# A change to a kernel

A Trainium2 kernel in raw Bass. Each change is traced through the code before it is run; then its result is given, and at the end why.

## The inputs

The reference program's inputs, by name, type and shape:

~~~text
L0_attn_x: float32 [2, 2048, 128]
L0_attn_W_in: float32 [642, 128]
L0_attn_conv_w: float32 [384, 1, 4]
L0_attn_conv_b: float32 [384]
L0_attn_A_log: float32 [2]
L0_attn_dt_bias: float32 [2]
L0_attn_D_skip: float32 [2]
L0_attn_W_out: float32 [128, 256]
L0_ffn_w_gate: float32 [128, 8]
L0_ffn_w_noise: float32 [128, 8]
L0_ffn_Wd: float32 [8, 128, 64]
L0_ffn_bd: float32 [8, 64]
L0_ffn_Wu: float32 [8, 64, 128]
L0_ffn_bu: float32 [8, 128]
L1_attn_W_q: float32 [128, 128]
L1_ffn_router_w: float32 [8, 128]
L1_ffn_w1: float32 [8, 512, 128]
L1_ffn_b1: float32 [8, 512]
L1_ffn_w2: float32 [8, 128, 512]
L1_ffn_b2: float32 [8, 128]
~~~

## The kernel

This version passes the check below. Parts that the changes do not touch are left out, as marked.

~~~python
from contextlib import ExitStack
import concourse.bass as bass
from concourse import mybir
F32 = mybir.dt.float32
F32R = mybir.dt.float32r
I32 = mybir.dt.int32
U32 = mybir.dt.uint32
ALU = mybir.AluOpType
ACT = mybir.ActivationFunctionType
AX = mybir.AxisListType
P = 128
TILE = 512
CH = TILE // P
NT = 8
NB = 2
NCHUNK = NT * CH
H = 2
N = 64
TAPS = 4
HIST = TAPS - 1
NE = 8
M0 = 4
FT = 4
EPS = 1e-5
SERIES = 9
T = NT // NB * TILE
TC = T // P
BLK = 512
NCAP = T // BLK
NBK = 2 * T // BLK + NE - 1
BIAS = FT + 1
ROW = P + 2
NROW = NE * NCAP + NBK - NE
C_ID, C_TRI, C_ONE, C_REV = 0, P, 2 * P, 3 * P
# ... lines 35 to 40 left out
class Steps:
    def __init__(self, sem, per):
        self.sem, self.per = sem, per
# ... lines 44 to 48 left out
    def wait(self, eng, back=0):
        eng.wait_ge(self.sem, self.base + self.k - back)
# ... lines 51 to 54 left out
    def end(self):
        assert self.k == self.per, (self.sem, self.k, self.per)
def weave(*parts):
    parts = list(parts)
    while parts:
        for p in list(parts):
            if next(p, parts) is parts:
                parts.remove(p)
def advance(part, n):
    for _ in range(n):
        next(part, None)
# ... lines 66 to 96 left out
POOL_ROUND = (
# ... lines 98 to 101 left out
    (),
    ((MOE, 11, 3), (SSD, 5, 1), (FRONT, 4, 0)),
    ((SSD, 6, 1), (FRONT, 5, 0)),
# ... lines 105 to 113 stand in the diff
        if i == 0:
            after_first()
def in_round(table, i, b, stages):
# ... lines 117 to 125 left out
def build_kernel(nc, x, xT, W_inT, conv_w, conv_b, A_log, dt_bias, D_skip, W_outT, w_gate, WdT, bd,
                 Wu, bu, Wq, router_wT, w1T, w2T, bias, const, sel, pad, out, wd, xs_d, ys_d):
    ctx = ExitStack()
    with ctx:
        def sb(name, shape, dt=F32):
            return ctx.enter_context(nc.sbuf_tensor(name, shape, dt))
        def bank(name):
            return ctx.enter_context(nc.psum_tensor(name, [P, 512], F32))
        def sem(name):
            return ctx.enter_context(nc.semaphore(name))
# ... lines 136 to 140 left out
        small_sb = sb("small_sb", [P, 3, H])
        Wout_sb = sb("Wout_sb", [P, H, P])
# ... lines 143 to 150 left out
        ident = const_sb[:, C_ID:C_ID + P]
# ... lines 152 to 176 left out
        BC = [sb(f"BC{b}", [P, TILE]) for b in range(NB)]
        xs = [sb(f"xs{b}", [P, H, TILE]) for b in range(NB)]
        z2 = [sb(f"z2{b}", [P, H, TILE]) for b in range(NB)]
# ... lines 180 to 182 left out
        E = sb("E", [P, H, CH, P])
        Cs = sb("Cs", [N, H, TILE])
        xdt = sb("xdt", [P, H, CH, P])
# ... lines 186 to 191 left out
        x1 = [sb(f"x1{b}", [P, CH, P]) for b in range(NB)]
        x1T = sb("x1T", [P, TILE])
        x1T_hi, x1T_lo = sb("x1T_hi", [P, TILE], F32R), sb("x1T_lo", [P, TILE], F32R)
        h0 = sb("h0", [P, M0, TILE])
# ... lines 196 to 201 left out
        stats = {k: (sb(f"bn{k}", [P, CH, 6]), sb(f"mv{k}", [P, CH, 2]), sb(f"rstd{k}", [P, CH]))
                 for k in ("ln1", "ln2", "ln4")}
        shift = {k: sb(f"shift{k}", [P, CH]) for k in ("ln1", "ln2", "ln4")}
# ... lines 205 to 223 left out
        pos = [sb(f"pos{b}", [P, 2, TC], U32) for b in range(NB)]
# ... lines 225 to 230 left out
        kb = [sb(f"kb{b}", [P, NBK]) for b in range(NB)]
        bmul = sb("bmul", [P, NBK, BIAS, NE])
        bsel = [sb(f"bsel{b}", [P, NBK, BIAS]) for b in range(NB)]
# ... lines 234 to 249 stand in the diff
        LATE = NT - 2
        s_first = sem("s_first")
        s_in0 = sem("s_in0")
# ... lines 253 to 276 left out
        s_state = Steps(sem("s_state"), 1 + CH * H)
        s_yd, s_yg = sem("s_yd"), sem("s_yg")
        s_ln = {k: (Steps(sem(f"s_{k}"), (2 * CH if k == "ln4" else 1) + CH + (CH - 1)),
                    sem(f"s_{k}v"), sem(f"s_{k}r")) for k in ("ln1", "ln2", "ln4")}
        s_norm = {k: sem(f"s_{k}n") for k in ("ln1", "ln2", "ln4")}
# ... lines 282 to 289 left out
        s_x2T, s_G = sem("s_x2T"), sem("s_G")
# ... lines 291 to 303 left out
        s_did0, s_did = sem("s_did0"), sem("s_did")
        s_xt, s_xehi, s_xelo = sem("s_xt"), sem("s_xehi"), sem("s_xelo")
        s_up, s_relu, s_hhi, s_hlo, s_down = (sem(n) for n in
# ... lines 307 to 314 stand in the diff
            pe.matmul(dst, a_hi, b_hi, start=start, stop=False)
            pe.matmul(dst, a_hi, b_lo, start=False, stop=False)
            return pe.matmul(dst, a_lo, b_hi, start=False, stop=stop)
        @block.sync
        def _(sp_):
# ... lines 320 to 337 left out
            def tile(t, b):
# ... lines 339 to 347 left out
                if t >= 1:
                    sp_.wait_ge(s_ln["ln1"][0].sem, s_ln["ln1"][0].per * (t - 1) + 1)
                sp_.dma_start(x_sb[:], x[:, CH * t:CH * (t + 1), :]).then_inc(s_x, 16)
            for t in range(NT):
                tile(t, t % NB)
                lo, hi = t % 4 * NROW // 4 * BLK, (t % 4 + 1) * NROW // 4 * BLK
# ... lines 354 to 371 stand in the diff
                              wd[bass.ds(e, 1), :, :].rearrange("o p q -> (o p) q")).then_inc(s_stage[n % 2], 16)
            def back(u):
                b, i = divmod(u, NT // NB)
# ... lines 375 to 401 stand in the diff
            bn, mv, _ = stats[k]
            if t >= 1:
                dve.wait_ge(s_ln[k][2], 4 * t)
# ... lines 405 to 409 left out
            for c in range(CH):
                st.wait(dve, back=CH - 1)
                ins = nc.vector.bn_aggr(mv[:, c, :], bn[:, c, :])
                if c == CH - 1:
                    ins.then_inc(s_ln[k][1], 1)
# ... lines 415 to 418 left out
        def ln_pool(pool, k, t):
            bn, mv, rstd = stats[k]
            L, r, per = nc.gpsimd, s_ln[k][2], 4
            pool.wait_ge(s_ln[k][1], t + 1)
            if t >= 1:
                pool.wait_ge(s_norm[k], t)
            L.tensor_scalar(rstd[:], mv[:, :, 1], EPS, None, ALU.add).then_inc(r, 1)
            L.tensor_scalar(shift[k][:], mv[:, :, 0], -1.0, None, ALU.mult).then_inc(r, 1)
            pool.wait_ge(r, per * t + 1)
            L.tensor_tensor(rstd[:], rstd[:], half[:], ALU.pow).then_inc(r, 1)
            pool.wait_ge(r, per * t + 3)
            L.tensor_tensor(shift[k][:], shift[k][:], rstd[:], ALU.mult).then_inc(r, 1)
        def ln_act(act, k, t, x):
            act.wait_ge(s_ln[k][2], 4 * (t + 1))
            for c in range(CH):
                ins = nc.scalar.activation(x[:, c, :], x[:, c, :], ACT.Identity,
                                           scale=stats[k][2][:, c:c + 1], bias=shift[k][:, c:c + 1])
            ins.then_inc(s_norm[k], 1)
# ... lines 437 to 484 left out
        def router_act(act, t):
            act.wait_ge(s_ra.sem, s_ra.per * t + 12)
# ... lines 487 to 587 left out
        def sorter_act(act, b):
            act.wait_ge(s_rb.sem, s_rb.per * b + R_EXP2)
            nc.scalar.activation(e2[:], dd[:], ACT.Exp).then_inc(s_rbexp, 1)
            act.wait_ge(s_rb.sem, s_rb.per * b + R_GZ)
            nc.scalar.activation(gz[:], gz[:], ACT.Exp).then_inc(s_rbexp, 1)
        @block.tensor
        def _(pe):
# ... lines 595 to 608 left out
            def ssd(t, b, k):
                if k < H:
# ... lines 611 to 616 left out
                    for c in range(CH):
                        mm = pe.transpose(ps4[3][:, c, :], xs[b][:, h, c * P:(c + 1) * P], ident)
                    mm.then_inc(s_ssd, 1)
# ... lines 620 to 623 left out
                    else:
                        if t >= 3:
                            pe.wait_ge(s_G, t - 2)
                        if t >= 1:
                            pe.wait_ge(s_state.sem, s_state.per * t)
                    pe.matmul(ps[(2, 5)[h]][:, :], ones, dAU[:, h, :, :], start=True, stop=True
                              ).then_inc(s_ssd, 1)
                elif k == 2:
                    pe.wait_ge(s_xdt, 2 * t + 2)
                    for c in range(CH):
                        mm = pe.transpose(ps4[3][:, c, 0:N], BC[b][0:N, c * P:(c + 1) * P],
                                          ident[0:N, 0:N])
                    mm.then_inc(s_ssd, 1)
                    pe.wait_ge(s_C0, 16 * (t + 1))
                    if t >= 1:
                        pe.wait_ge(s_ln["ln1"][0].sem, s_ln["ln1"][0].per * (t - 1) + LN_RES)
                    for c in range(CH):
                        q = slice(c * P, (c + 1) * P)
                        mm = pe.matmul(ps4[4][:, c, :], BC[b][0:N, q], C0[b][:, q], start=True, stop=True)
                    mm.then_inc(s_ssd, 1)
                elif k < 5:
# ... lines 645 to 648 left out
                    else:
                        pe.wait_ge(s_state.sem, s_state.per * t + 1 + CH)
                    for c in range(CH):
                        mm = pe.matmul(ps4[2][0:N, c, :], Bw[:, h, c, :], xdt[:, h, c, :],
                                       start=True, stop=True)
                    mm.then_inc(s_ssd, 1)
                elif k < 7:
# ... lines 656 to 658 left out
                    pe.wait_ge(s_state.sem, s_state.per * t + 1 + CH * (h + 1))
                    if h == 1:
                        pe.wait_ge(s_yd, 2 * t + 1)
                    else:
                        if t >= 1:
                            pe.wait_ge(s_yd, 2 * t)
                        if t >= 2:
                            pe.wait_ge(s_ln["ln2"][0].sem, s_ln["ln2"][0].per * (t - 2) + LN_RES)
# ... lines 667 to 669 left out
                    for c in range(CH):
                        mm = pe.matmul(ps4[5][:, c, :], state[:, h, c, :], Cs[:, h, c * P:(c + 1) * P],
                                       start=False, stop=c == CH - 1, skip_group_check=True)
                    mm.then_inc(s_ssd, 1)
                elif k == 7:
                    pe.wait_ge(s_yg, 2 * t + 2)
                    pe.wait_ge(s_M, 2 * t + 2)
                    if t >= 2:
                        pe.wait_ge(s_x2T, t - 1)
                    for c in range(CH):
                        for h in range(H):
                            mm = pe.matmul(ps4[4][:, c, :], yg[b][:, h, c * P:(c + 1) * P],
                                           Wout_sb[:, h, :], start=h == 0, stop=h == 1)
                    mm.then_inc(s_scan, 1)
            A, B, A4, B4 = ps[6], ps[7], ps4[6], ps4[7]
            def moe(t, b, k):
                if k == 1:
# ... lines 687 to 689 left out
                    for c in range(CH):
                        mm = pe.transpose(A4[:, c, :], x1[b][:, c, :], ident)
                    mm.then_inc(s_moe, 1)
                elif k == 2:
# ... lines 694 to 696 left out
                    for c in range(CH):
                        mm = pe.matmul(B[:, c * NE:(c + 1) * NE], x1T[:, c * P:(c + 1) * P], wgate_sb[:],
                                       start=True, stop=True)
                    mm.then_inc(s_moe, 1)
# ... lines 701 to 712 left out
                elif k == 6:
                    pe.wait_ge(s_ra.sem, s_ra.per * (t + 1))
                    pe.wait_ge(s_moeA, 6 * t + A_H2)
                    for c in range(CH):
                        mm = pe.transpose(A4[0:2 * NE, c, :], g16[:, c, :].bitcast(F32), ident)
                    mm.then_inc(s_moe, 1)
# ... lines 719 to 726 left out
                elif k in (9, 10):
# ... lines 728 to 730 left out
                    if t > LATE:
                        pe.wait_ge(s_x2T, t)
                    for c in (0, 1) if k == 9 else (2, 3):
# ... lines 734 to 737 left out
                        mm = pe.matmul(ps4[5][:, c, :], gT[:, q], bu_r[:, 1, :], start=False, stop=True)
                    if k == 10:
                        mm.then_inc(s_moeO, 1)
            def tail(t, b, k):
                if k == 1:
                    pe.wait_ge(s_norm["ln2"], t + 1)
                    pe.wait_ge(s_ln["ln1"][0].sem, s_ln["ln1"][0].per * min(t + 2, NT))
                    pe.wait_ge(s_M, 2 * min(t + 3, NT))
                    pe.wait_ge(s_state.sem, s_state.per * min(t + 3, NT))
                    if t < LATE:
                        for c in range(CH):
                            mm = pe.transpose(ps4[4][:, c, :], x2[:, c, :], ident)
                        mm.then_inc(s_tail, 1)
                    for c in range(CH):
                        mm = pe.matmul(ps[2 if t < LATE else 5][:, 0:P], x2[:, c, :], x2[:, c, :], start=c == 0,
                                       stop=c == CH - 1)
                    mm.then_inc(s_tail, 1)
                    if t >= LATE:
                        pe.wait_ge(s_G, t + 1)
                        for c in range(CH):
                            mm = pe.transpose(ps4[5][:, c, :], x2[:, c, :], ident)
                        mm.then_inc(s_tail, 1)
            def attention(b, bank, part):
                if part == 0:
                    pe.wait_ge(s_G, NT // NB * (b + 1))
                    pe.wait_ge(s_x2T, NT // NB * (b + 1))
# ... lines 764 to 774 left out
            def half(g, bank, lag):
                b, i = divmod(g, TC // 2)
# ... lines 777 to 780 left out
                for k in range(2):
                    c = 2 * i + k
                    u = NT // NB * b + c // CH
                    mm = pe.matmul(bank[:, k * (P + NE):(k + 1) * (P + NE)],
                                   x2T[:, u, (c % CH) * P:(c % CH + 1) * P], KR[b][:], start=True, stop=True)
                mm.then_inc(s_pre, 1)
            def ranks(b, bank):
                pe.wait_ge(s_rb.sem, s_rb.per * b + R_SUM)
# ... lines 789 to 795 left out
            def turn_x(n):
                pe.wait_ge(s_xg[n % 2], 16 * (n // 2 + 1))
                if n == 0:
                    pe.wait_ge(s_x2T, LATE)
                    pe.wait_ge(s_ln["ln1"][0].sem, s_ln["ln1"][0].per * NT)
# ... lines 801 to 821 stand in the diff
                if f == 0:
                    pe.wait_ge(s_xehi, n + 1)
                    pe.wait_ge(s_xelo, n + 1)
                    pe.wait_ge(s_stage[n % 2], 16 * (n // 2 + 1))
                if q == 0:
                    pe.wait_ge(s_rb.sem, s_rb.per)
                    pe.wait_ge(s_Bw, 2 * NT)
                if q >= RU:
                    pe.wait_ge(s_hhi, q + 1 - RU)
                r, st = slice(f * P, (f + 1) * P), stage[n % 2]
                mm3(pe, ps[up_bank[q % RU]][:, :], st[:, 0, r], st[:, 1, r], xe_hi[n % 2], xe_lo[n % 2]
                    ).then_inc(s_up, 1)
            def down(q):
                n, f = divmod(q, FT)
                pe.wait_ge(s_hhi, q + 1)
                if f == 0:
                    if n == 0:
                        pe.wait_ge(s_G, LATE)
                        pe.wait_ge(s_state.sem, s_state.per * NT)
# ... lines 841 to 844 left out
                r, st, i, dst = slice(f * P, (f + 1) * P), stage[n % 2], q % RH, ps[down_bank[n % 2]][:, :]
                pe.matmul(dst, st[:, 2, r], h1_hi[i], start=f == 0, stop=False)
# ... lines 847 to 864 stand in the diff
                    if q == QA + 1:
                        attention(1, ps[7], 1)
# ... lines 867 to 879 stand in the diff
                if i == NT and g < 4:
                    for k in (0, 1):
# ... lines 882 to 889 stand in the diff
                        f(*a)
                    ahead(i, g)
            def time_steps():
                pe.wait_ge(s_in0, 16 * 6)
                for n in range(NCHUNK):
                    mm = pe.matmul(ps[7][:, n * H:(n + 1) * H], xT_sb[:, n // CH, (n % CH) * P:(n % CH + 1) * P],
                                   Win_sb[:, 640:642], start=True, stop=True)
                mm.then_inc(s_p0["pe"], 1)
# ... lines 898 to 901 left out
                pe.matmul(ps[6][:, 0:H * NCHUNK], tri, flat, start=True, stop=True)
                pe.matmul(ps[5][:, 0:H * NCHUNK], ones, flat, start=True, stop=True).then_inc(s_p0["pe"], 1)
                pe.wait_ge(s_p0["act"], 4)
# ... lines 905 to 911 stand in the diff
            def split(t, b, k):
                if t == 1 and k == 0:
# ... lines 914 to 918 left out
                if t >= 1:
                    act.wait_ge(s_tap.sem, s_tap.per * t)
# ... lines 921 to 923 left out
            def front(t, b, k):
# ... lines 925 to 931 left out
                elif k < 5:
# ... lines 933 to 935 left out
                    S.activation(z2[b][:, k - 3, :], ps[(b + k) % 2][:, :], ACT.Tanh, scale=0.5
# ... lines 937 to 942 left out
                if 2 <= k < 5:
                    i = k - 2
                    act.wait_ge(s_tap.sem, s_tap.per * t + (TAPS - 1) * (i + 1))
# ... lines 946 to 957 left out
            def ssd(t, b, k):
                if k < H:
# ... lines 960 to 970 left out
                    S.activation(E[:, k, :, :], E[:, k, :, :], ACT.Exp, scale=-1.0).then_inc(s_exp, 1)
            A, B = ps[6], ps[7]
# ... lines 973 to 994 left out
            def tail(t, b, k):
                if k == 0:
                    ln_act(act, "ln2", t, x2)
                else:
                    act.wait_ge(s_tail, 2 * t + (1 if t < LATE else 2))
                    S.activation(x2T[:, t, :], ps[4 if t < LATE else 5][:, :], ACT.Copy).then_inc(s_x2T, 1)
# ... lines 1001 to 1007 left out
            def norm(g):
                b, i = divmod(g, TC // 2)
                act.wait_ge(s_ln3r, 4 * (g + 1))
                act.wait_ge(s_pev, g + 1)
                for k in range(2):
                    at = slice(2 * g + k, 2 * g + k + 1)
                    ins = S.activation(x3[b][:, 2 * i + k, 0:P], xp[:, g % 4, k, 0:P], ACT.Identity,
                                       scale=rstd3[:, at], bias=shift3[:, at])
                ins.then_inc(s_ln3n, 1)
            def split_x(n):
                act.wait_ge(s_xt, n + 1)
                if n == 0:
                    act.wait_ge(s_wst, 16 * NT)
                if n >= 2:
                    act.wait_ge(s_up, FT * (n - 1))
                S.activation(xe_hi[n % 2], ps[4][:, :], ACT.Copy).then_inc(s_xehi, 1)
            def out_y(n):
                b, j = divmod(n, NBK)
                act.wait_ge(s_down, FT * (n + 1))
                if n >= 2:
# ... lines 1028 to 1042 stand in the diff
                    if q >= RH:
                        act.wait_ge(s_hlo, q + 1 - RH)
                    S.activation(h1[q % RH], bank[:, :], ACT.Relu, bias=bsel[b][:, j, f:f + 1]
                                 ).then_inc(s_relu, 1)
                    if q >= RH:
# ... lines 1048 to 1069 stand in the diff
                        keep(2 * g + k, ps[k])
                if i == NT and 1 <= g < 5:
                    for k in (0, 1):
# ... lines 1073 to 1080 stand in the diff
                        f(*a)
                    ahead(i, g)
            def time_steps():
# ... lines 1084 to 1089 left out
                ps6v = ps[6][:, 0:H * NCHUNK].rearrange("p (n h) -> p n h", h=H)
                ps5v = ps[5][:, 0:H * NCHUNK].rearrange("p (n h) -> p n h", h=H)
# ... lines 1092 to 1094 left out
                S.activation(cols[:, :, :, K_REST], cols[:, :, :, K_REST], ACT.Exp).then_inc(s_p0["act"], 1)
                S.activation(cols[:, :, :, K_TOT], cols[:, :, :, K_TOT], ACT.Exp).then_inc(s_p0["act"], 1)
                act.wait_ge(s_in, 16 * 10)
# ... lines 1098 to 1104 stand in the diff
            p0 = Steps(s_p0chain, 0)
            p0.begin(0)
            def do(ins):
# ... lines 1108 to 1123 left out
            def taps(t, b, i):
# ... lines 1125 to 1129 left out
                for k in range(TAPS - 1):
                    if k:
                        s_tap.wait(dve)
                    s_tap.inc(V.scalar_tensor_tensor(out=a, in0=raw[:, i, k:k + TILE],
                                                     scalar=convw_sb[:, i, k:k + 1], in1=a,
                                                     op0=ALU.mult, op1=ALU.add))
# ... lines 1136 to 1138 left out
            def front(t, b, k):
                if 1 <= k < 4:
                    yield from taps(t, b, k - 1)
                if 3 <= k < 6:
# ... lines 1143 to 1145 left out
                    V.scalar_tensor_tensor(out=dst, in0=dst, scalar=1.0, in1=acc[:, i, :],
                                           op0=ALU.add, op1=ALU.mult).then_inc(s_conv, 1)
# ... lines 1148 to 1155 left out
            def ssd(t, b, k):
# ... lines 1157 to 1198 left out
                elif k < 7:
                    h = k - 5
                    dve.wait_ge(s_ssd, 10 * t + (S_Y0, S_Y1)[h])
                    V.scalar_tensor_tensor(out=yd[b][:, h, :], in0=xs[b][:, h, :],
                                           scalar=small_sb[:, 2, h:h + 1], in1=ps[5][:, :],
                                           op0=ALU.mult, op1=ALU.add).then_inc(s_yd, 1)
                    yield
                elif k == 8:
# ... lines 1207 to 1210 left out
                    if t >= 2:
                        dve.wait_ge(s_moe, 11 * (t - 2) + E_XT)
                        dve.wait_ge(s_ln["ln2"][0].sem, s_ln["ln2"][0].per * (t - 2) + LN_RES)
# ... lines 1214 to 1252 left out
            def tail(t, b, k):
                if k == 1:
                    dve.wait_ge(s_tail, 2 * t + (2 if t < LATE else 1))
                    V.tensor_tensor(G[t // (NT // NB)][:], G[t // (NT // NB)][:], ps[2 if t < LATE else 5][:, 0:P],
                                    ALU.add).then_inc(s_G, 1)
                    yield
            def attention(b, bank):
                dve.wait_ge(s_KIp, 2 * b + 1)
                V.tensor_tensor(KR[b][:, 0:P], bank[:, 0:P], ident, ALU.add)
                V.tensor_copy(Gr[:], bank[:, P:P + NE]).then_inc(s_Gr, 1)
                yield
            def attention2(b, bank):
                dve.wait_ge(s_KIp, 2 * b + 2)
                V.tensor_tensor(KR[b][:, P:P + NE], bank[:, P + NE:P + 2 * NE], rwc[:], ALU.add
                                ).then_inc(s_KI, 1)
                yield
            def stats3(g):
# ... lines 1270 to 1274 left out
                for k in range(2):
                    s_ln3.wait(dve, back=1)
# ... lines 1277 to 1291 left out
            def dest(n):
                b, j = divmod(n, NBK)
                dve.wait_ge(s_xg[n % 2], 16 * (n // 2 + 1))
# ... lines 1295 to 1306 stand in the diff
                dve.wait_ge(s_xt, n + 1)
                V.tensor_tensor(xe_lo[n % 2], ps[4][:, :], xe_hi[n % 2].bitcast(F32), ALU.subtract
                                ).then_inc(s_xelo, 1)
            def take_y(n):
                dve.wait_ge(s_yt, n + 1)
                if n >= RY:
# ... lines 1313 to 1319 stand in the diff
                for k in range(2):
                    at = slice(2 * g + k, 2 * g + k + 1)
                    ins = V.tensor_scalar(x3[b][:, 2 * i + k, 0:P], xp[:, g % 4, k, 0:P], rstd3[:, at], shift3[:, at],
                                          ALU.mult, ALU.add)
                ins.then_inc(s_ln3n, 1)
# ... lines 1325 to 1335 stand in the diff
                        if k == 1:
                            st.wait(dve, back=CH - 1)
                        st.inc(V.scalar_tensor_tensor(out=o[:, c, :], in0=y[:, k, c, :],
                                                      scalar=gate[b][:, k, at:at + 1],
                                                      in1=x3[b][:, at, 0:P] if k == 0 else o[:, c, :],
# ... lines 1341 to 1363 stand in the diff
                    if q == QA + 1:
                        weave(attention2(1, ps[7]))
                    if QA + 3 <= q < QA + 3 + TC // 2:
                        weave(stats3(TC // 2 + q - QA - 3))
                    if QA + 5 <= q < QA + 5 + TC // 2:
# ... lines 1369 to 1382 stand in the diff
                    yield from attention(0, ps[0])
                if (i, g) == (NT, 0):
# ... lines 1385 to 1388 left out
                if i == NT and 2 <= g < 6:
                    for k in (0, 1):
                        yield from logits3(2 * (g - 2) + k)
# ... lines 1392 to 1405 stand in the diff
                V.tensor_copy(sel_r[:], sel_sb)
                do(V.tensor_copy(bu_r[:, 0, :], bu_sb[:]))
# ... lines 1408 to 1412 left out
                raw_dt = ps[7][:, 0:H * NCHUNK].rearrange("p (n h) -> p n h", h=H)
                do(V.tensor_tensor(v_[:], raw_dt, small_sb[:, 1:2, :].to_broadcast([P, NCHUNK, H]), ALU.add))
# ... lines 1415 to 1417 left out
                do(V.tensor_scalar(s2[:], u_[:], 2.0, None, ALU.add))
# ... lines 1419 to 1422 left out
                for k in range(SERIES - 2, 0, -1):
                    do(V.scalar_tensor_tensor(out=q_[:], in0=q_[:], scalar=1.0 / (2 * k + 1), in1=s2[:],
                                              op0=ALU.add, op1=ALU.mult))
                do(V.tensor_scalar(q_[:], q_[:], 1.0, 2.0, ALU.add, ALU.mult))
                do(V.tensor_tensor(q_[:], q_[:], s_[:], ALU.mult))
                do(V.scalar_tensor_tensor(out=dtv[:], in0=v_[:], scalar=0.0, in1=q_[:], op0=ALU.max,
                                          op1=ALU.add))
                do(V.scalar_tensor_tensor(out=dA[:], in0=dtv[:], scalar=-1.0,
                                          in1=expA[:, :].unsqueeze(1).to_broadcast([P, NCHUNK, H]),
                                          op0=ALU.mult, op1=ALU.mult))
                dve.wait_ge(s_rwc, 1)
                V.scalar_tensor_tensor(out=rwc[:], in0=ps[4][:, 0:NE], scalar=-1.0 / P, in1=rw_sb[:],
                                       op0=ALU.mult, op1=ALU.add)
# ... lines 1436 to 1438 left out
                V.tensor_copy(cols[:, :, :, K_DA], dA[:]).then_inc(s_p0["dve"], 1)
                dve.wait_ge(s_prep, 1)
                dve.wait_ge(s_p0["act"], 4)
# ... lines 1442 to 1448 stand in the diff
        def _(pool):
            L = nc.gpsimd
            def split(t, b, k):
# ... lines 1452 to 1455 left out
                L.tensor_tensor(x_lo[b][:], xt, x_hi[b][:].bitcast(F32), ALU.subtract).then_inc(s_xlo, 1)
            def decays(t, b):
# ... lines 1458 to 1460 left out
                if t >= 2:
                    pool.wait_ge(s_exp, 2 * (t - 1))
                    pool.wait_ge(s_state.sem, s_state.per * (t - 1))
                L.tensor_copy(cur[b][:], cols[:, CH * t:CH * (t + 1), :, :]).then_inc(s_cur, 1)
                pool.wait_ge(s_cur, t + 1)
                for h in range(H):
                    if t >= 1:
                        pool.wait_ge(s_ssd, 10 * (t - 1) + (S_ROW0, S_ROW1)[h])
                    L.tensor_tensor(dAU[:, h, :, :], tri.unsqueeze(1).to_broadcast([P, CH, P]),
                                    cur[b][:, :, h, K_DA:K_DA + 1].to_broadcast([P, CH, P]), ALU.mult
                                    ).then_inc(s_dAU, 1)
            def parts(src, hi, lo, hisem, losem, n):
                L.tensor_copy(hi, src).then_inc(hisem, 1)
                pool.wait_ge(hisem, n)
                L.tensor_tensor(lo, src, hi.bitcast(F32), ALU.subtract).then_inc(losem, 1)
# ... lines 1476 to 1483 left out
            def ssd(t, b, k):
                if k < H:
                    h = k
                    pool.wait_ge(s_exp, 2 * t + h + 1)
                    L.affine_select(out=E[:, h, :, :], in_=E[:, h, :, :], compare_op=ALU.is_ge, fill=0.0,
# ... lines 1489 to 1491 left out
                    L.tensor_tensor(Cs[:, h, :], C0[b][:], Cs[:, h, :], ALU.mult).then_inc(s_Cs, 1)
                elif k in (5, 6):
# ... lines 1494 to 1496 left out
                    L.tensor_tensor(yg[b][:, h, :], yd[b][:, h, :], z2[b][:, h, :], ALU.mult
# ... lines 1498 to 1500 left out
            def moe(t, b, k):
                if k == 1:
# ... lines 1503 to 1505 left out
                    L.tensor_tensor(x1T_lo[:], x1T[:], x1T_hi[:].bitcast(F32), ALU.subtract
# ... lines 1507 to 1514 left out
            def norm3(g):
                at = slice(2 * g, 2 * g + 2)
                pool.wait_ge(s_ln3v, g + 1)
                L.tensor_scalar(rstd3[:, at], mv3[:, at, 1], EPS, None, ALU.add).then_inc(s_ln3r, 1)
                L.tensor_scalar(shift3[:, at], mv3[:, at, 0], -1.0, None, ALU.mult).then_inc(s_ln3r, 1)
                pool.wait_ge(s_ln3r, 4 * g + 1)
# ... lines 1521 to 1532 stand in the diff
                b = n // NBK
# ... lines 1534 to 1540 stand in the diff
                    for g in range(TC // 2):
                        if (QA + 4 + g) // FT == n:
# ... lines 1543 to 1552 stand in the diff
                for u in range(NT // NB, NT):
                    ln_pool(pool, "ln4", u)
            def ahead(i, g):
# ... lines 1556 to 1565 stand in the diff
                        f(*a)
                    ahead(i, g)
            rounds(round_, between)
            experts()
def layouts(i):
# ... lines 1571 to 1584 left out
    const[:, C_CAP:C_CAP + NE] = T * np.arange(NE) - 1
# ... lines 1586 to 1591 left out
    pad[:, P + 1] = T + np.arange(NROW * BLK)
    bias = np.concatenate([f["L1_ffn_b1"].reshape(NE, FT, P), f["L1_ffn_b2"].reshape(NE, 1, P)], 1)
# ... lines 1594 to 1620 left out
def kernel(**inputs):
# ... lines 1622 to 1627 left out
    for name, a in data.items():
        arrays[f"in_{name}"] = a
        args[name] = nc.dram_tensor(f"in_{name}", a.shape, mybir.dt.from_np(a.dtype), kind="ExternalInput").ap()
    args["out"] = nc.dram_tensor("out_x", (P, NCHUNK, P), F32, kind="ExternalOutput").ap()
    args["wd"] = nc.dram_tensor("w_split", (NE, P, 4 * TILE), F32).ap()
    args["xs_d"] = [nc.dram_tensor(f"x_sorted{b}", (NROW * BLK, ROW), F32).ap() for b in range(NB)]
    args["ys_d"] = [nc.dram_tensor(f"y_back{b}", (2 * T + NROW * BLK, P), F32).ap() for b in range(NB)]
# ... lines 1635 to 1638 left out
~~~

## The check

Each version is built for the chip and then run in the instruction-level simulator with its race detector on. The run must end, and the outputs must be finite and agree with the reference within bounds. A version can fail by a data race, a semaphore race, a deadlock, NaN or inf, wrong values, a read of memory that it has not written, or a refusal by the build. The simulator fills memory that was never written with NaN and refuses most reads of bytes that still belong to an earlier tile. The race detector takes semaphore waits and drains, with what follows from them, as order. Queue order serves between TensorE's matmuls and transposes, except in the row-tile case below; on another engine it does not order a compute instruction's write after an earlier compute instruction's read, whatever the distance. It also counts as data races, when nothing orders them, two engines on one PSUM bank and 32-partition quadrant, reads included; two matmuls from different row tiles of one tiling mode into one bank and quadrant; and two Pool instructions in which different Q7 cores both read or both write the same 16 partitions, the cores being counted from each operand's start partition. A wait on an engine's compute instruction covers its earlier compute instructions. Most reads of SBUF or PSUM bytes last written under another tensor's name are refused, padding included.

## Change 1, to the kernel above

~~~diff
--- before.py
+++ after.py
@@ -105,9 +105,8 @@
     ((FRONT, 6, 0),),
 )
 URGENT = ((MOE, 11), (SSD, 0), (SSD, 1), (SSD, 2), (SSD, 3), (SSD, 4), (SSD, 5), (SSD, 6), (TAIL, 1))
-QA = 10
+QA = 0
 QS = QA + 13
-HOOK = {(NT + 2, 1): 1, (NT + 2, 2): 1, (NT + 2, 3): 2, (NT + 2, 4): 2, (NT + 2, 5): 2, (NT + 2, 6): 2}
 def rounds(do, after_first):
     for i in range(NT + 3):
         do(i, i % 2)
@@ -234,16 +233,18 @@
         sched = [sb(f"sched{b}", [P, 2, NBK], I32) for b in range(NB)]
         xg = [sb(f"xg{b}", [P, CH, ROW]) for b in range(2)]
         stage = [sb(f"stage{b}", [P, 4, TILE], F32R) for b in range(2)]
-        RH, RU, RY, LAG = 4, 3, 4, 2
-        did, didf = [sb(f"did{b}", [P, CH], U32) for b in range(RY)], sb("didf", [P, CH])
+        RH, RU, RY, RD, LAG = 4, 3, 6, 8, 2
+        did, didf = [sb(f"did{b}", [P, CH], U32) for b in range(RD)], sb("didf", [P, CH])
         xe_hi, xe_lo = [wst[:, b, :] for b in range(2)], [wst[:, 2 + b, :] for b in range(2)]
         h1 = [acc[:, 0, :], acc[:, 1, :], raw[:, 0, 0:TILE], raw[:, 1, 0:TILE]]
         h1_hi = [x_hi[0][:], x_hi[1][:], Win_hi[:, 0:TILE], sb("h1_hi3", [P, TILE], F32R)[:]]
         h1_lo = [x_lo[0][:], x_lo[1][:], Win_lo[:, 0:TILE], sb("h1_lo3", [P, TILE], F32R)[:]]
         yT = [dAU[:, b, :, :].rearrange("p c q -> p (c q)") for b in range(2)]
-        ysb = [E[:, b, :, :] for b in range(2)] + [z2[0][:, h, :].rearrange("p (c q) -> p c q", c=CH) for h in range(H)]
-        yl = [v[:, :, :].rearrange("p k (c q) -> p k c q", c=CH) for v in xs]
-        o_sb = [xdt[:, b, :, :] for b in range(2)]
+        ysb = [E[:, b, :, :] for b in range(2)] + [v[:, h, :].rearrange("p (c q) -> p c q", c=CH)
+                                                 for v in z2 for h in range(H)]
+        yl = [v.rearrange("p k (c q) -> p k c q", c=CH) for v in
+              (xs[0][:, :, :], xs[1][:, :, :], h0[:, 0:2, :], h0[:, 2:4, :])]
+        o_sb = [xdt[:, b, :, :] for b in range(2)] + [v[:] for v in x1]
         ps = [bank(f"ps{i}") for i in range(8)]
         ps4 = [p[:, :].rearrange("p (c q) -> p c q", c=CH) for p in ps]
         up_bank, down_bank = (0, 1, 3), (2, 6)
@@ -307,8 +308,8 @@
                                               ("s_up", "s_relu", "s_hhi", "s_hlo", "s_down"))
         s_yT, s_yt, s_ysb = sem("s_yT"), sem("s_yt"), sem("s_ysb")
         s_ysc = [sem(f"s_ysc{b}") for b in range(RY)]
-        s_yl = [sem(f"s_yl{b}") for b in range(2)]
-        s_out = [sem(f"s_out{b}") for b in range(2)]
+        s_yl = [sem(f"s_yl{b}") for b in range(4)]
+        s_out = [sem(f"s_out{b}") for b in range(4)]
         block = ctx.enter_context(nc.Block())
         R_EXP2, R_GZ, R_SUM, R_POS, R_SCHED = 12, 13, 23, 29, 45
         def mm3(pe, dst, a_hi, a_lo, b_hi, b_lo, start=True, stop=True):
@@ -354,18 +355,20 @@
                 sp_.dma_start(xs_d[t // 4][lo:hi, :], pad[lo:hi, :]).then_inc(s_pad, 16)
             keep(NT - 1)
             sp_.wait_ge(s_wst, 16 * NT)
-            def load(n):
+            def load_x(n):
                 b, j = divmod(n, NBK)
                 if j == 0:
                     sp_.wait_ge(s_rb.sem, s_rb.per * b + R_SCHED)
                     sp_.wait_ge(s_scat, 16 * 2 * TC * (b + 1))
                 row = sp_.value_load(sched[b][0:1, 0, j:j + 1], min_val=0, max_val=NROW - 1)
-                e = sp_.value_load(sched[b][0:1, 1, j:j + 1], min_val=0, max_val=NE - 1)
                 if n >= 2:
                     sp_.wait_ge(s_xt, n - 1)
                     sp_.wait_ge(s_did, n - 1)
                 sp_.dma_start(xg[n % 2][:], xs_d[b].rearrange("(n p c) r -> n p c r", p=P, c=CH)[bass.ds(row, 1), :, :, :]
                               .rearrange("o p c r -> (o p) c r")).then_inc(s_xg[n % 2], 16)
+            def load_w(n):
+                b, j = divmod(n, NBK)
+                e = sp_.value_load(sched[b][0:1, 1, j:j + 1], min_val=0, max_val=NE - 1)
                 if n >= 2:
                     sp_.wait_ge(s_down, FT * (n - 1))
                 sp_.dma_start(stage[n % 2][:, :, :].rearrange("p k q -> p (k q)").bitcast(F32),
@@ -375,27 +378,36 @@
                 sp_.wait_ge(s_yg, 2 * NT)
                 for k in range(RY):
                     sp_.wait_ge(s_ysc[k], 16 * CH * (((b + 1) * NBK + RY - 1 - k) // RY))
-                if u >= 2:
-                    sp_.wait_ge(s_ln["ln4"][0].sem, s_ln["ln4"][0].per * (u - 2) + 2 * CH)
-                sp_.dma_start(yl[u % 2], ys_d[b][0:2 * T, :].rearrange("(s p c) q -> p s c q", s=2, p=P)
-                              [:, :, CH * i:CH * (i + 1), :]).then_inc(s_yl[u % 2], 16)
+                if u >= 4:
+                    sp_.wait_ge(s_ln["ln4"][0].sem, s_ln["ln4"][0].per * (u - 4) + 2 * CH)
+                sp_.dma_start(yl[u % 4], ys_d[b][0:2 * T, :].rearrange("(s p c) q -> p s c q", s=2, p=P)
+                              [:, :, CH * i:CH * (i + 1), :]).then_inc(s_yl[u % 4], 16)
             def store(u):
                 sp_.wait_ge(s_norm["ln4"], u + 1)
-                sp_.dma_start(out[:, CH * u:CH * (u + 1), :], o_sb[u % 2]).then_inc(s_out[u % 2], 16)
-            for n in range(NB * NBK):
-                load(n)
-                for u in range(NT // NB):
-                    if n == NBK + 4 + 2 * u:
-                        back(u)
-                    if n == NBK + 8 + 2 * u:
-                        store(u)
+                sp_.dma_start(out[:, CH * u:CH * (u + 1), :], o_sb[u % 4]).then_inc(s_out[u % 4], 16)
+            for b in range(NB):
+                last = NBK * (b + 1)
+                for n in range(NBK * b, last):
+                    if n % NBK == 0:
+                        load_x(n)
+                        load_x(n + 1)
+                        load_w(n)
+                    else:
+                        if n + 1 < last:
+                            load_x(n + 1)
+                        load_w(n)
+                    for u in range(NT // NB):
+                        if n == NBK + 6 + 2 * u:
+                            back(u)
+                        if n == NBK + 9 + 2 * u:
+                            store(u)
             for u in range(NT // NB, NT):
                 back(u)
-                if u > NT // NB:
-                    store(u - 1)
+            for u in range(NT // NB - 1, NT - 1):
+                store(u)
             store(NT - 1)
-            for k in range(2):
-                sp_.wait_ge(s_out[k], 16 * NT // 2)
+            for k in range(4):
+                sp_.wait_ge(s_out[k], 16 * NT // 4)
         LN_RES = 1
         def ln_stats(dve, k, t, src):
             st = s_ln[k][0]
@@ -801,21 +813,17 @@
                 else:
                     pe.wait_ge(s_xehi, n)
                     pe.wait_ge(s_xelo, n)
-                if n == 4:
-                    pe.wait_ge(s_ysb, 1)
                 for c in range(CH):
                     mm = pe.transpose(ps4[4][:, c, :], xg[n % 2][:, c, 0:P], ident)
                 mm.then_inc(s_xt, 1)
             def turn_y(n):
                 pe.wait_ge(s_yT, n + 1)
                 if n == 0:
-                    pe.wait_ge(s_xehi, 4)
-                    pe.wait_ge(s_xelo, 4)
+                    pe.wait_ge(s_x2T, NT)
                 else:
-                    pe.wait_ge(s_x2T, NT)
                     pe.wait_ge(s_ysb, n)
                 for c in range(CH):
-                    mm = pe.transpose(ps4[4 if n == 0 else 5][:, c, :], yT[n % 2][:, c * P:(c + 1) * P], ident)
+                    mm = pe.transpose(ps4[5][:, c, :], yT[n % 2][:, c * P:(c + 1) * P], ident)
                 mm.then_inc(s_yt, 1)
             def up(q):
                 n, f = divmod(q, FT)
@@ -847,18 +855,17 @@
                 pe.matmul(dst, st[:, 3, r], h1_hi[i], start=False, stop=False)
                 pe.wait_ge(s_hlo, q + 1)
                 pe.matmul(dst, st[:, 2, r], h1_lo[i], start=False, stop=f == FT - 1).then_inc(s_down, 1)
-            def experts():
-                last = NB * NBK * FT
-                turn_x(0)
-                turn_x(1)
-                up(0)
-                up(1)
-                yield
-                for q in range(last):
+            def experts(b):
+                first, last = NBK * FT * b, NBK * FT * (b + 1)
+                turn_x(NBK * b)
+                turn_x(NBK * b + 1)
+                up(first)
+                up(first + 1)
+                for q in range(first, last):
                     n, f = divmod(q, FT)
                     if q + LAG < last:
                         up(q + LAG)
-                    if f == 1 and n + 2 < NB * NBK:
+                    if f == 1 and n + 2 < NBK * (b + 1):
                         turn_x(n + 2)
                     if q == QA:
                         attention(1, ps[7], 0)
@@ -867,13 +874,11 @@
                     if QA + 2 <= q < QA + 2 + TC // 2:
                         half(TC // 2 + q - QA - 2, ps[7], 1)
                     down(q)
-                    if f == 2 and n >= 1:
+                    if f == 2 and n > NBK * b:
                         turn_y(n - 1)
                     if q == QS + 3:
                         ranks(1, ps[7])
-                    yield
-                turn_y(NB * NBK - 1)
-                yield
+                turn_y(NBK * (b + 1) - 1)
             def ahead(i, g):
                 if (i, g) in ((NT - 1, 6), (NT - 1, 7)):
                     attention(0, ps[0], g - 6)
@@ -882,8 +887,6 @@
                         half(2 * g + k, ps[k], 2)
                 if (i, g) == (NT, 7):
                     ranks(0, ps[0])
-                advance(expert, HOOK.get((i, g), 0))
-            expert = experts()
             def round_(i, b):
                 for g, calls in enumerate(in_round(PE_ROUND, i, b, (None, front, ssd, moe, tail))):
                     for f, *a in calls:
@@ -905,7 +908,8 @@
                 pe.wait_ge(s_prep, 1)
             pe.wait_ge(s_prep0, 1)
             rounds(round_, time_steps)
-            weave(expert)
+            for b in range(NB):
+                experts(b)
         @block.scalar
         def _(act):
             S = nc.scalar
@@ -1028,15 +1032,15 @@
                     act.wait_ge(s_yt, n - 1)
                 S.activation(yT[n % 2], ps[down_bank[n % 2]][:, :], ACT.Identity, bias=bsel[b][:, j, FT:FT + 1]
                              ).then_inc(s_yT, 1)
-            def experts():
-                split_x(0)
-                split_x(1)
-                yield
-                for q in range(NB * NBK * FT):
+            def experts(b):
+                first, last = NBK * FT * b, NBK * FT * (b + 1)
+                split_x(NBK * b)
+                split_x(NBK * b + 1)
+                for q in range(first, last):
                     n, f = divmod(q, FT)
-                    b, j = divmod(n, NBK)
+                    j = n - NBK * b
                     bank = ps[up_bank[q % RU]]
-                    if j == 0 and f == 0:
+                    if q == first:
                         act.wait_ge(s_rb.sem, s_rb.per * (b + 1))
                         act.wait_ge(s_conv, 3 * NT)
                     act.wait_ge(s_up, q + 1)
@@ -1048,22 +1052,20 @@
                         act.wait_ge(s_down, q + 1 - RH)
                     S.activation(h1_hi[q % RH], bank[:, :], ACT.Relu, bias=bsel[b][:, j, f:f + 1]
                                  ).then_inc(s_hhi, 1)
-                    if f == 0 and n >= 1:
+                    if f == 0 and j >= 1:
                         out_y(n - 1)
-                    if f == 2 and n + 2 < NB * NBK:
+                    if f == 2 and j + 2 < NBK:
                         split_x(n + 2)
                     if QA + 2 <= q < QA + 2 + TC // 2:
                         keep(TC // 2 + q - QA - 2, ps[7])
                     if q == QS + 1:
                         sorter_act(act, 1)
-                    u, at = divmod(n - NBK - 6, 2)
+                    u, at = divmod(n - NBK - 8, 2)
                     if 0 <= u < NT // NB and at == 0 and f == 2:
-                        ln_act(act, "ln4", u, o_sb[u % 2])
-                    yield
-                out_y(NB * NBK - 1)
-                for u in range(NT // NB, NT):
-                    ln_act(act, "ln4", u, o_sb[u % 2])
-                yield
+                        ln_act(act, "ln4", u, o_sb[u % 4])
+                out_y(NBK * (b + 1) - 1)
+                if b == 1:
+                    ln_act(act, "ln4", NT // NB - 1, o_sb[NT // NB - 1])
             def ahead(i, g):
                 if i == NT and g < 4:
                     for k in (0, 1):
@@ -1073,8 +1075,6 @@
                         norm(2 * (g - 1) + k)
                 if (i, g) == (NT, 6):
                     sorter_act(act, 0)
-                advance(expert, HOOK.get((i, g), 0))
-            expert = experts()
             def round_(i, b):
                 for g, calls in enumerate(in_round(ACT_ROUND, i, b, (split, front, ssd, moe, tail))):
                     for f, *a in calls:
@@ -1098,7 +1098,8 @@
                 act.wait_ge(s_prep, 1)
             act.wait_ge(s_prep0, 1)
             rounds(round_, time_steps)
-            weave(expert)
+            for b in range(NB):
+                experts(b)
         @block.vector
         def _(dve):
             V = nc.vector
@@ -1295,12 +1296,12 @@
                 dve.wait_ge(s_rb.sem, s_rb.per * (b + 1))
                 if n >= 1:
                     dve.wait_ge(s_did, n)
-                if n >= RY:
-                    dve.wait_ge(s_ysc[n % RY], 16 * CH * (n // RY))
+                if n >= RD:
+                    dve.wait_ge(s_ysc[(n - RD) % RY], 16 * CH * ((n - RD) // RY + 1))
                 V.tensor_scalar(didf[:], xg[n % 2][:, :, P], kb[b][:, j:j + 1], float(T), ALU.not_equal, ALU.mult
                                 ).then_inc(s_did0, 1)
                 dve.wait_ge(s_did0, n + 1)
-                V.tensor_tensor(did[n % RY][:], didf[:], xg[n % 2][:, :, P + 1], ALU.add).then_inc(s_did, 1)
+                V.tensor_tensor(did[n % RD][:], didf[:], xg[n % 2][:, :, P + 1], ALU.add).then_inc(s_did, 1)
                 yield
             def low_x(n):
                 dve.wait_ge(s_xehi, n + 1)
@@ -1313,7 +1314,7 @@
                     dve.wait_ge(s_ysc[n % RY], 16 * CH * (n // RY))
                 if n == 0:
                     dve.wait_ge(s_scan, NT)
-                V.tensor_copy(ysb[n % RY], ps4[4 if n == 0 else 5]).then_inc(s_ysb, 1)
+                V.tensor_copy(ysb[n % RY], ps4[5]).then_inc(s_ysb, 1)
             def norm3(g):
                 b, i = divmod(g, TC // 2)
                 dve.wait_ge(s_ln3r, 4 * (g + 1))
@@ -1325,11 +1326,11 @@
                 yield
             def finish(u):
                 b, i = divmod(u, NT // NB)
-                st, y, o = s_ln["ln4"][0], yl[u % 2], o_sb[u % 2]
+                st, y, o = s_ln["ln4"][0], yl[u % 4], o_sb[u % 4]
                 st.begin(u)
-                dve.wait_ge(s_yl[u % 2], 16 * (u // 2 + 1))
-                if u >= 2:
-                    dve.wait_ge(s_out[u % 2], 16 * (u // 2))
+                dve.wait_ge(s_yl[u % 4], 16 * (u // 4 + 1))
+                if u >= 4:
+                    dve.wait_ge(s_out[u % 4], 16 * (u // 4))
                 for k in range(2):
                     for c in range(CH):
                         at = CH * i + c
@@ -1341,23 +1342,22 @@
                                                       op0=ALU.mult, op1=ALU.add))
                         yield
                 yield from ln_stats(dve, "ln4", u, o)
-            def experts():
+            def experts(b):
                 sort = sorter_dve(dve, 1, ps[7])
                 done = None
-                low_x(0)
-                low_x(1)
-                yield
-                for q in range(NB * NBK * FT):
+                for n in (NBK * b, NBK * b + 1):
+                    low_x(n)
+                    weave(dest(n))
+                for q in range(NBK * FT * b, NBK * FT * (b + 1)):
                     n, f = divmod(q, FT)
                     i = q % RH
                     dve.wait_ge(s_hhi, q + 1)
                     V.tensor_tensor(h1_lo[i], h1[i], h1_hi[i].bitcast(F32), ALU.subtract
                                     ).then_inc(s_hlo, 1)
-                    if f == 1:
-                        weave(dest(n))
-                    if f == 2 and n + 2 < NB * NBK:
+                    if f == 2 and n + 2 < NBK * (b + 1):
                         low_x(n + 2)
-                    if f == 3 and n >= 1:
+                        weave(dest(n + 2))
+                    if f == 3 and n > NBK * b:
                         take_y(n - 1)
                     if q == QA:
                         weave(attention(1, ps[7]))
@@ -1369,14 +1369,12 @@
                         weave(logits3(TC // 2 + q - QA - 5))
                         weave(norm3(TC // 2 + q - QA - 5))
                     advance(sort, {0: 7, 1: 6, 2: 4, 3: 6, 5: 6, 6: 7, 7: 7, 8: 6}.get(q - QS, 0))
-                    u, at = divmod(n - NBK - 5, 2)
+                    u, at = divmod(n - NBK - 7, 2)
                     if 0 <= u < NT // NB and at == 0:
                         if f == 0:
                             done = finish(u)
                         advance(done, (0, 6, 6, 5)[f])
-                    yield
-                take_y(NB * NBK - 1)
-                yield
+                take_y(NBK * (b + 1) - 1)
             sort0 = sorter_dve(dve, 0, ps[0])
             def ahead(i, g):
                 if (i, g) == (NT - 1, 7):
@@ -1392,14 +1390,12 @@
                 for _ in range({(NT, 6): 13, (NT, 7): 10, (NT + 1, 0): 12, (NT + 1, 1): 13, (NT + 1, 2): 2}.get((i, g), 0)):
                     next(sort0, None)
                     yield
-            expert = experts()
             def round_(i, b):
                 for g, calls in enumerate(in_round(DVE_ROUND, i, b, (None, front, ssd, moe, tail))):
                     urgent = [({front: FRONT, ssd: SSD, moe: MOE, tail: TAIL}[f], a[-1]) in URGENT
                               for f, *a in calls]
                     weave(*(f(*a) for (f, *a), u in zip(calls, urgent) if u))
                     weave(*(f(*a) for (f, *a), u in zip(calls, urgent) if not u), ahead(i, g))
-                    advance(expert, HOOK.get((i, g), 0))
             def time_steps():
                 dve.wait_ge(s_in, 16 * 10)
                 do(V.tensor_scalar(Wout_sb[:], Wout_sb[:], 0.5, None, ALU.mult))
@@ -1442,7 +1438,8 @@
                 V.tensor_tensor(cols[:, :, :, K_REST], cols[:, :, :, K_TOT], cols[:, :, :, K_CS], ALU.subtract
                                 ).then_inc(s_p0["dve"], 1)
             rounds(round_, time_steps)
-            weave(expert)
+            for b in range(NB):
+                experts(b)
             for u in range(NT // NB, NT):
                 weave(finish(u))
         @block.gpsimd
@@ -1521,12 +1518,13 @@
                 L.tensor_tensor(rstd3[:, at], rstd3[:, at], half[:, 0:2], ALU.pow).then_inc(s_ln3r, 1)
                 pool.wait_ge(s_ln3r, 4 * g + 3)
                 L.tensor_tensor(shift3[:, at], shift3[:, at], rstd3[:, at], ALU.mult).then_inc(s_ln3r, 1)
-            def scatter(b, c):
-                if c == 0:
+            def scatter(b, lo, hi):
+                if lo == 0:
                     pool.wait_ge(s_pad, 16 * 4 * (b + 1))
                     pool.wait_ge(s_ln3n, TC // 2 * (b + 1))
                     pool.wait_ge(s_rb.sem, s_rb.per * b + R_POS)
-                for k in range(2):
+                for i in range(lo, hi):
+                    c, k = divmod(i, 2)
                     L.indirect_dma_start(xs_d[b][:, :], bass.IndirectOffsetOnAxis(ap=pos[b][:, k, c:c + 1], axis=0),
                                          x3[b][:, c, :], None).then_inc(s_scat, 16)
             def put_y(n):
@@ -1534,7 +1532,7 @@
                 pool.wait_ge(s_ysb, n + 1)
                 pool.wait_ge(s_did, n + 1)
                 for c in range(CH):
-                    L.indirect_dma_start(ys_d[b][:, :], bass.IndirectOffsetOnAxis(ap=did[n % RY][:, c:c + 1], axis=0),
+                    L.indirect_dma_start(ys_d[b][:, :], bass.IndirectOffsetOnAxis(ap=did[n % RD][:, c:c + 1], axis=0),
                                          ysb[n % RY][:, c, :], None).then_inc(s_ysc[n % RY], 16)
             def experts():
                 for n in range(NB * NBK):
@@ -1543,10 +1541,9 @@
                             norm3(TC // 2 + g)
                     if n >= 1:
                         put_y(n - 1)
-                    if 8 <= n < 12:
-                        for c in range(4):
-                            scatter(1, 4 * (n - 8) + c)
-                    u, at = divmod(n - NBK - 5, 2)
+                    if 5 <= n < 13:
+                        scatter(1, 4 * (n - 5), 4 * (n - 4))
+                    u, at = divmod(n - NBK - 7, 2)
                     if 0 <= u < NT // NB and at == 0:
                         ln_pool(pool, "ln4", u)
                 put_y(NB * NBK - 1)
@@ -1556,10 +1553,9 @@
                 if i == NT and 1 <= g < 5:
                     for k in (0, 1):
                         norm3(2 * (g - 1) + k)
-                at = {(NT, 7): (0, 2), (NT + 1, 2): (2, 5), (NT + 1, 3): (5, 8), (NT + 1, 4): (8, 11),
-                      (NT + 1, 6): (11, 14), (NT + 1, 7): (14, 16)}.get((i, g), (0, 0))
-                for c in range(*at):
-                    scatter(0, c)
+                at = {(NT, 7): (0, 5), (NT + 1, 1): (5, 11), (NT + 1, 3): (11, 15), (NT + 1, 6): (15, 32)}.get((i, g))
+                if at:
+                    scatter(0, *at)
             def round_(i, b):
                 for g, calls in enumerate(in_round(POOL_ROUND, i, b, (split, front, ssd, moe, None))):
                     for f, *a in calls:
~~~

### Trace

1. Hunks in order.
   - QA goes from 10 to 0 (QS 13), and HOOK is removed.
   - Buffers: RY is 6, RD is 8 for `did`. `ysb` takes in both `z2`, `yl` takes in `h0` (4 slots), and `o_sb` takes in `x1` (4 slots). `s_yl` and `s_out` have four each.
   - SP: `load` is split into `load_x` and `load_w`. `back` and `store` use slot u % 4 and move to later n.
   - PE: `turn_y(0)` moves from bank 4 to bank 5, and `experts(b)` runs per batch after the rounds.
   - ACT: `experts(b)`, with the `ln4` offset going from 6 to 8 and a new end part.
   - DVE: `dest` is prefetched and guarded by RD, and the `ln4` offset becomes 7.
   - Pool: `scatter(b, lo, hi)`, and the batch-1 scatters go at n = 5..12.

2. Constants: T = 2048, TC = 16, NBK = 8 + 7 = 15. Experts run n = 0..29 and q = 0..119, with batch 1 at n = 15..29.

3. SP loads. The order is x0, x1, w0, x2, w1, x3, w2. `load_x(2)` waits `s_xt` ≥ 1 and `s_did` ≥ 1. PE `turn_x(0)` and DVE `dest(0)` in the prologue supply both. In the middle, `load_w(n)` waits `s_down` ≥ 4(n-1), the end of block n-2, and the first use is `up(4n)` at q = 4n-2. At the seam, `load_x(16)` waits `s_xt` ≥ 15 and `s_did` ≥ 15, both met in batch 0. `load_w(16)` waits `s_down` ≥ 60, which `down(59)` supplies. No cycle here.

4. Banks. Does `turn_y(0)` in bank 5 meet the last tail's data? It waits `s_x2T` ≥ NT, and that copy is the last reader of bank 5 for t = 7. The removed `s_ysb` wait at n == 4 guarded bank 4 only because `turn_y(0)` sat there. Later `turn_x` calls wait `s_xehi` and `s_xelo` ≥ n, so both readers of bank 4 are finished.

5. `did` ring. `dest(8)` waits `s_ysc[0]` ≥ 64, the four DMAs of `put_y(0)`. `dest(14)` waits `s_ysc[0]` ≥ 128, those of `put_y(6)`. Can a later put fill the count early? `put_y(12)` needs `take_y(12)`, which itself waits for 128. Closed.

6. New views. `take_y(0)` waits `s_scan` ≥ NT. The last output matmul needs `s_yg` ≥ 16, so Pool has finished with both `z2`. `h0` is filled by `back(2)` at SP n = 25, after all batch-0 `s_ysc`. Those follow expert work on PE, ACT and DVE queued after the rounds, so the old readers are covered. `x1` is first overwritten in `finish(2)` at n = 26.

7. Batch-1 sort. DVE `stats3` runs at q = 3..10 and `norm3` at q = 5..12. Pool's `norm3` falls at n = 1 (g 0..3) and n = 2 (g 4..7). Pool's `put_y(0)` between them needs `take_y(0)` at q = 7, ahead of DVE's `norm3` of g = 4 at q = 9. The sorter ends at q = 21. Pool's first batch-1 scatter comes after `put_y(4)`, thus after DVE q = 23. The ranges give 32 scatters per batch (5 + 6 + 4 + 17 and 8 × 4), so `s_scat` reaches 512 and 1024.

8. SP back and store. `back(u)` is issued at n = 21, 23, 25, 27 and `store(u)` at n = 24, 26, 28. n = 30 is never reached. The tail loop `range(NT // NB - 1, NT - 1)` gives stores 3..6, then `store(NT - 1)`. All eight are issued, each behind `sp_.wait_ge(s_norm["ln4"], u + 1)`; the last needs 8.

9. Who raises `s_norm["ln4"]`? Only `ln_act`, by one at each call. In the ACT loop `divmod(n - NBK - 8, 2)` with n = 23, 25, 27, 29 gives u = 0, 1, 2, 3, all with at == 0. Since n = 29 is in range, u = 3 is done inside the loop at q = 118.

10. After the loop the code has `if b == 1: ln_act(act, "ln4", NT // NB - 1, ...)`, that is u = 3 a second time. The removed lines `for u in range(NT // NB, NT): ln_act(...)` covered u = 4..7. Does something replace them? The ACT hunk runs unbroken from `rounds(round_, time_steps)` through `experts(b)` to `@block.vector`, with no call for u = 4..7. DVE keeps `weave(finish(u))` and Pool keeps `ln_pool` for those tiles, so only ACT lost its share.

11. Count: four calls in the loop plus one duplicate make 5. Pool's `ln_pool` for u = 4 waits 4 and for u = 5 waits 5; u = 6 waits 6, which never comes. SP passes stores 3 and 4, then `store(5)` waits 6 for ever. ACT has no instruction left that could raise it. `finish(6)` on DVE cannot rescue it, since DVE does not touch this semaphore.

12. The duplicate also harms data. It rewrites `o_sb[3]` in place while `store(3)` waits only for `s_norm` ≥ 4, which the first call already meets. It also reads `rstd` and `shift` while Pool's u = 4 call may rewrite them behind the same threshold of 4. In time the duplicate follows `out_y(29)` directly, while `store(3)` and Pool's u = 4 work come after the last `s_ysc`, which needs that `out_y`. The accesses are therefore far apart in practice, but no wait at 4 orders them. Whether the detector credits the fifth increment to a wait for 4 decides if it reports a data race first. Tiles 4..7 would also be stored unnormalised if anything let them through.

13. Weighing. The missing `ln_act` calls stall SP at `store(5)` and Pool at u = 6 on every schedule. The race around the duplicate is the main rival because it would be met slightly earlier. The forecast is a hang.

Verdict before the run: it deadlocks (chance of passing: 2 in 100).

### Result

The version failed with a data race.

~~~text
RaceCondition: Single-core race (core 0)
READ(x11) without proper synchronization with prior op WRITE(x11) which is Activation instruction #719, but this READ is only synchronized with Activation instructions through #718. The current op is SDMA packets on HWDGE queue of SP (qSPDynamicHW) engines 0,1,2,3,4,5,6,7,8,9,10,11,12,13,14,15 (#139 on engine 0).
Prior Instruction I-5963 : ACT Activation wait:S[s_ln4r]>=16 out=[dt.float32@x11_set:[[512, 128], [1, 128]]] in=[dt.float32@x11_set:[[512, 128], [1, 128]], dt.float32@shiftln4_set:[[4, 128], [1, 1]], dt.float32@rstdln4_set:[[4, 128], [1, 1]], 0] func=ActivationFunctionType.Identity 
Current Instruction I-1161 :  SP DMACopy wait:S[s_ln4n]>=4 out=[dt.float32@out_x_set+1536:[[4096, 128], [1, 512]]] in=[dt.float32@x11_set:[[512, 128], [1, 512]]] queue=qSPDynamicHW mode=Copy oob_is_err=True cce_op=AluOpType.bypass single_packet=False ant_dge_precooked=True  update:S[s_out3]+=16
~~~

## Trying a fix

Steps 10 and 12 found this. The prior write with `s_ln4r` >= 16 is the repeated `ln_act` of u = 3 on `x11`, that is `o_sb[3]`; the read is `store(3)`, at `s_ln4n` >= 4. The end part must call u = 4..7 instead, which also cures step 11's stall.

~~~diff
--- before.py
+++ after.py
@@ -1066,5 +1066,6 @@
                 out_y(NBK * (b + 1) - 1)
                 if b == 1:
-                    ln_act(act, "ln4", NT // NB - 1, o_sb[NT // NB - 1])
+                    for u in range(NT // NB, NT):
+                        ln_act(act, "ln4", u, o_sb[u % 4])
             def ahead(i, g):
                 if i == NT and g < 4:
~~~

With u = 0..3 in the loop and u = 4..7 after it, `s_ln4n` reaches 8, so every `store` and `ln_pool` wait can be met. `finish(7)` waits for `store(3)` before it rewrites `x11`, and `ln_act` waits for Pool's counts up to 32. What remains is the second use of the four `yl` and `o_sb` slots; the printed waits cover it, so a pass is expected. Chance of passing: 91 in 100.

The patched version passed the check.

The run confirms that the patched version passes the check; it was not run on a chip. The one hunk cures both parts, each `ln4` tile being normalised once and `s_norm["ln4"]` reaching 8. It gives up nothing of the change, and the only waits it adds are `ln_act`'s own, on Pool's counts for tiles 4 to 7. The hang behind the race was read from the code: no run reached it, and the run does not prove that half of the hunk alone.

## Why change 1 failed

A wait for 4 covers ACT's work up to the fourth increment and nothing between it and the fifth; the code and the message bear this out. Before the change one `ln_act` per tile protected `store(u)`, and `finish` waited on `s_out` before reusing a slot. A chip would be harmed (not run): tile 3 is likely scaled and shifted twice, then SP stalls at `store(5)`.

The trace in hindsight. Step 13 went wrong: it forecast the hang and called the race "the main rival". Step 12 had the right pair, but left open "Whether the detector credits the fifth increment to a wait for 4". The fifth increment does not disturb that wait's count, being ordered after the fourth on ACT, yet the wait orders none of the work between the two. As step 12 says, no wait at 4 orders the pair, and the message shows that no other wait does: the latest ACT work that `store(3)` is known to follow is `out_y(29)`, through `s_ysc`, and the duplicate comes just after it.

SP's printed queue settles the ranking. `store(3)` comes before `store(4)` and `store(5)`, and `store(5)` is the first of SP's stores to starve. Nothing that `store(3)` or the queue before it waits for comes from the calls that starve, so the unordered read is issued whether or not Pool already stands at u = 6.

The counts in steps 9 to 11 hold. The hang is a real second fault of the failing version by the code, not run to that point.

To carry over. When a change shifts the loop offset of an in-place step and adds a tail call, list which tile each call handles. A tile done twice leaves its reader's counted wait met by the first call, so the second write is unordered unless another wait covers it, and that race can be met before the hang from the tiles left out.
